# A change to a kernel

A Trainium2 kernel in raw Bass. Each change is traced through the code before it is run; then its result is given, and at the end why.

## The kernel

This version passes the check below. Parts that the changes do not touch are left out, as marked.

~~~python
from contextlib import ExitStack
import concourse.bass as bass
from concourse import mybir
ALU = mybir.AluOpType
ACT = mybir.ActivationFunctionType
AX = mybir.AxisListType
F32 = mybir.dt.float32
F16 = mybir.dt.float16
P = 128
BANK = 512
BIG = 3.0e38
GROUPS = 32
EPS_NORM = 1e-5
def wait(eng, sem, value):
    if isinstance(value, int) and value <= 0:
        return
    eng.wait_ge(sem, value)
def each_row(eng, rows, blk, row):
    n = rows // blk
    row(-1, blk - 1, False, False, True)
    for k in range(blk):
        row(0, k, k > 0, True, True)
    with eng.Fori(1, n - 1) as b:
        for k in range(blk):
            row(b, k, True, True, True)
    for k in range(blk):
        row(n - 1, k, True, True, k < blk - 1)
    row(n, 0, True, False, False)
BY_DVE = {4: (), 8: (4, 5, 6)}
def copied(eng, S, r, h, nh):
    mine = [n for n in range(nh) if (n in BY_DVE[nh]) == (h in BY_DVE[nh])]
    wait(eng, S["ptv" if h in BY_DVE[nh] else "pt"], r * len(mine) + mine.index(h) + 1)
def two_layers(nc, x, ln_w, ln_b, wq0, wk0, wv0, wg0, wb0, wg0_b, wrep, wrep_b,
               pair_bias1, wq1, wk1, wv1, wg1, wg1_b, wo1, bo1, ident, out):
    C, H, W = x.shape
    JT = W // P
    NH0 = wb0.shape[1]
    D0 = wq0.shape[1] // NH0
    NH1 = pair_bias1.shape[0]
    D1 = wq1.shape[1] // NH1
    D = W
    MT = wq0.shape[1] // P
    GS = W // GROUPS
    COUNT = float(C * H * GS)
    SCALE0 = float(D0) ** -0.5
    SCALE1 = float(D1) ** -0.5
    QR = 4
    CH = QR * W
    NCH = H // QR
    PR = 2
    PW = PR * W
    NP = H // PR
    NR1 = C
    BW = 32
    with ExitStack() as ctx:
        def sb(name, shape, dt=F32):
            return ctx.enter_context(nc.sbuf_tensor(name, shape, dt))
        def sem(name):
            return ctx.enter_context(nc.semaphore(name))
        ps = ctx.enter_context(nc.psum_tensor("ps", [P, 8, BANK], F32))
        psS = [ps[:, b, :].rearrange("p (t k) -> p t k", t=JT) for b in (0, 1)]
        psT = [ps[:, b, :].rearrange("p (t j) -> p t j", t=JT) for b in (2, 3)]
        psJ = [ps[:, b, :].rearrange("p (t j) -> p t j", t=2) for b in (4, 5, 6)]
        psO = ps[:, 7, :].rearrange("p (m j) -> p m j", m=2)
        psA = [ps[0:3 * BW, b:b + 2, :] for b in (0, 2)]
        ident_sb = sb("ident_sb", [P, P])
        ones = sb("ones", [P, P])
        wq0_sb, wk0_sb, wv0_sb, wg0_sb = (sb(n, [P, MT * P]) for n in ("wq0_sb", "wk0_sb", "wv0_sb", "wg0_sb"))
        wb0_sb = sb("wb0_sb", [P, BW])
        gb0 = sb("gb0", [P, MT])
        gb1 = sb("gb1", [P, MT])
        rb0 = sb("rb0", [P, 1])
        split0 = {n: sb(f"{n}0_parts", [P, 2, MT * P], F16) for n in "qkvg"}
        split1 = {n: sb(f"{n}1_parts", [P, 2, MT, D], F16) for n in "qkvg"}
        wrep_sb = sb("wrep_sb", [P, MT, C])
        wo1_parts = sb("wo1_parts", [P, 2, MT, D], F16)
        bo1_sb = sb("bo1_sb", [P, JT, D])
        nbias0 = sb("nbias0", [P, NH0, JT, W])
# ... lines 79 to 83 left out
        bias_parts = nc.dram_tensor("bias_parts", [3, NH0, H, W], F32, kind="Internal").ap()
        gsum = sb("gsum", [P, 2, GROUPS])
        gtot = sb("gtot", [P, 2, GROUPS])
        st = sb("st", [P, 8, GROUPS])
        tall = sb("tall", [P, 4])
        mean_r, rstd_r = sb("mean_r", [P, PR, W]), sb("rstd_r", [P, PR, W])
        parts_sb = abuf[:].rearrange("p a n (m t k) -> p a (n m) t k", t=JT, k=W)
        x_in, w_in, b_in, xln, xres, x1 = (
            sb(n, [P, 2, PW]) for n in ("x_in", "w_in", "b_in", "xln", "xres", "x1"))
        wq1_sb, wk1_sb, wv1_sb, wg1_sb = (buf[:, n].rearrange("p (t d) -> p t d", t=MT)
                                          for buf in (w_in, b_in) for n in range(2))
        wo1_sb = xln[:, 1].rearrange("p (t d) -> p t d", t=MT)
        sqr = sb("sqr", [P, PW])
        sum1 = sb("sum1", [P, 2, PW])
        xparts = sb("xparts", [P, 2, 2, PW], F16)
        qk_sb = sb("qk_sb", [P, 4, MT, W], F16)
        HH0, HH1 = P // D0, P // D1
        stacked = sb("stacked", [P, 2, HH1, 2, MT, W], F16)
        stacked1 = stacked[:]
        stacked0 = stacked1.rearrange("p b h s m w -> p b (h s) m w")[:, :, 0:3 * HH0].rearrange(
            "p b (h s) m w -> p b h s m w", s=3)
        th_sb = sb("th_sb", [P, 2, MT, W])
        v_sb = sb("v_sb", [P, 2, JT, MT * P])
        p_sb = sb("p_sb", [P, 4, JT, W])
        pT_sb = sb("pT_sb", [P, NH1, JT, W])
# ... lines 109 to 113 left out
        og_sb = sb("og_sb", [P, MT, W])
        og_parts = sb("og_parts", [P, 2, MT, W], F16)
        late = [pT_sb[:].rearrange("p (a n h) t k -> p a n (h t k)", a=2, n=2)[:, a] for a in range(2)]
        late.append(p_sb[:].rearrange("p (n h) t k -> p n (h t k)", n=2))
        xa, wa, ba = ([abuf[:, a, 0], abuf[:, a, 1], late[a][:, 0], late[a][:, 1]] for a in range(3))
        r_in, xn, r_b, y_sb = (buf[:, n].rearrange("p (b t d) -> p b t d", b=2, t=JT)
                               for buf in (ya, sq) for n in range(2))
        xnT = sb("xnT", [P, 2, MT, W], F16)
        x1_dram = nc.dram_tensor("x1_dram", [C, H, W], F32, kind="Internal").ap()
        sp_seen = sem("sp_seen")
        wb0_in = sem("wb0_in")
        weights_in = sem("weights_in")
        consts_set = sem("consts_set")
        setup_done = sem("setup_done")
        split_step = sem("split_step")
        a_loaded = [sem(f"a_loaded{k}") for k in range(4)]
        a_prod, a_sum, a_sq = sem("a_prod"), sem("a_sum"), sem("a_sq")
        a_mm, a_out = sem("a_mm"), sem("a_out")
        a_stored = [sem("a_stored0"), sem("a_stored1")]
        st_step, st_red, st_mm = sem("st_step"), sem("st_red"), sem("st_mm")
        st_var, st_sqrt = sem("st_var"), sem("st_sqrt")
        parts_in, bias_ready = sem("parts_in"), sem("bias_ready")
        stats_ready = [sem("stats_ready0"), sem("stats_ready1")]
        def layer_sems(n):
            names = ("s", "t", "av", "q", "k", "v", "g", "r", "out", "max", "exp", "qh", "qe", "kh", "ke", "ve", "ge",
                     "pt", "ptv", "den", "wide", "gr", "gate", "oh", "oe", "fin", "xh", "st", "nstep", "ln", "sstep", "res", "xt", "xte", "seen")
            return {k: sem(f"l{n}_{k}") for k in names}
        S0, S1 = layer_sems(0), layer_sems(1)
        l1_stacked = [sem(f"l1_stacked{hh}") for hh in range(P // D1)]
        c_loaded = [sem("c_loaded0"), sem("c_loaded1")]
        c_stored = [sem("c_stored0"), sem("c_stored1")]
        e_loaded = [sem("e_loaded0"), sem("e_loaded1")]
        e_stored = [sem("e_stored0"), sem("e_stored1")]
        def by_pair(a):
            return a.rearrange("c (p r) j -> p c (r j)", r=PR)
        def by_chunk(a):
            return a.rearrange("c (n r) j -> n c (r j)", r=QR)
        x_c, w_c, b_c = by_chunk(x), by_chunk(ln_w), by_chunk(ln_b)
# ... lines 152 to 155 left out
        weight_loads = [
            (ident_sb[:], ident), (wq0_sb[:], wq0), (wk0_sb[:], wk0), (wv0_sb[:], wv0), (wg0_sb[:], wg0),
            (wrep_sb[:], wrep.rearrange("(t p) o -> p t o", p=P)),
            (gb0[:], wg0_b), (gb1[:], wg1_b), (rb0[:], wrep_b),
# ... lines 160 to 167 left out
        WEIGHTS = 16 * len(weight_loads)
        CONSTS = 3
        SETUP_OPS = 4
        block = ctx.enter_context(nc.Block())
        @block.sync
        def _(sp):
            sp.wait_ge(consts_set, 1)
            sp.dma_start(wb0_sb[:, 0:NH0], wb0).then_inc(wb0_in, 16)
            def load_chunk(n, k):
                wait(sp, a_mm, n - 3)
                sp.sem_inc(sp_seen, 1)
                wait(sp, a_sum, n * 2 - 4)
                sp.dma_start(xa[k], x_c[n]).then_inc(a_loaded[k], 16)
                sp.dma_start(wa[k], w_c[n]).then_inc(a_loaded[k], 16)
                sp.dma_start(ba[k], b_c[n]).then_inc(a_loaded[k], 16)
            def store_products(n, par):
                wait(sp, a_out, n + 1)
                for a in range(3):
                    sp.dma_start(parts_c[n, a], prod[a * BW:a * BW + NH0, par]).then_inc(a_stored[par], 16)
# ... lines 187 to 213 left out
            def load_pair(p, par):
                wait(sp, S0["res"], p - 1)
                sp.dma_start(x_in[:, par], x_p[p]).then_inc(c_loaded[par], 16)
                sp.dma_start(w_in[:, par], w_p[p]).then_inc(c_loaded[par], 16)
                sp.dma_start(b_in[:, par], b_p[p]).then_inc(c_loaded[par], 16)
            def store_pair(p, par):
                wait(sp, S0["fin"], p * 2 + 2)
                sp.dma_start(x1_p[p], x1[:, par]).then_inc(c_stored[par], 16)
            def row0(b, k, prv, cur, nxt):
                r = b * 4 + k
                if cur and k % 2 == 0 and not (isinstance(b, int) and b * 2 + k // 2 + 2 >= NP):
                    load_pair(b * 2 + k // 2 + 2, k // 2)
                if nxt:
                    par = (k + 1) % 2
                    sp.wait_ge(S0["qe"], r + 2)
                    for hh in range(HH0):
                        for a in range(2):
                            sp.dma_start(stacked0[a * D0:(a + 1) * D0, par, hh, 0],
                                         qk_sb[hh * D0:(hh + 1) * D0, a]).then_inc(S0["st"], 16)
                    sp.wait_ge(S0["ke"], r + 2)
                    for hh in range(HH0):
                        for a in range(2):
                            sp.dma_start(stacked0[a * D0:(a + 1) * D0, par, hh, 1:3],
                                         qk_sb[hh * D0:(hh + 1) * D0, 2:4]).then_inc(S0["st"], 16)
                if prv and cur and k % 2 == 1 and not (isinstance(b, int) and b * 2 + k // 2 < 1):
                    store_pair(b * 2 + k // 2 - 1, (k // 2 + 1) % 2)
            sp.wait_ge(setup_done, SETUP_OPS)
            load_pair(0, 0)
            load_pair(1, 1)
            each_row(sp, H, 4, row0)
            store_pair(NP - 1, 1)
            for par in range(2):
                sp.wait_ge(c_stored[par], 16 * (NP // 2))
            def load_row(r, par):
                wait(sp, S1["res"], r - 1)
                sp.dma_start(r_in[:, par], x1_l[r]).then_inc(e_loaded[par], 16)
            def store_row(r, par):
                wait(sp, S1["fin"], r + 1)
                sp.dma_start(out_l[r], y_sb[:, par]).then_inc(e_stored[par], 16)
            def row1(b, k, prv, cur, nxt):
# ... lines 254 to 256 left out
                if cur and not (isinstance(r, int) and r + 2 >= NR1):
                    load_row(r + 2, k)
                if nxt:
                    par = (k + 1) % 2
                    sp.wait_ge(S1["ke"], r + 2)
                    for hh in range(HH1):
                        for n in range(HH1):
                            q, k_ = n // 2, 2 + n % 2
                            sp.dma_start(stacked1[n * D1:(n + 1) * D1, par, hh],
                                         qk_sb[hh * D1:(hh + 1) * D1, q:k_ + 1:k_ - q]
                                         ).then_inc(l1_stacked[hh], 16)
            load_row(0, 0)
            load_row(1, 1)
            each_row(sp, NR1, 2, row1)
            store_row(NR1 - 1, 1)
            for par in range(2):
                sp.wait_ge(e_stored[par], 16 * (NR1 // 2))
        @block.gpsimd
        def _(pool):
            nc.gpsimd.memset(wb0_sb[:], 0.0).then_inc(consts_set, 1)
# ... lines 277 to 281 left out
            nc.gpsimd.tensor_scalar(gb1[:], gb1[:], 0.5, 0.0, ALU.mult, ALU.add).then_inc(setup_done, 1)
            nc.gpsimd.tensor_scalar(wv0_sb[:], wv0_sb[:], 0.5, 0.0, ALU.mult, ALU.add).then_inc(split_step, 1)
            nc.gpsimd.tensor_scalar(wv1_sb[:], wv1_sb[:], 0.5, 0.0, ALU.mult, ALU.add).then_inc(split_step, 1)
            pool.wait_ge(split_step, 2)
            whole = [(wq0_sb, split0["q"]), (wk0_sb, split0["k"]), (wv0_sb, split0["v"]), (wg0_sb, split0["g"]),
                     (wq1_sb, split1["q"]), (wk1_sb, split1["k"]), (wv1_sb, split1["v"]), (wg1_sb, split1["g"]),
                     (wo1_sb, wo1_parts)]
# ... lines 289 to 295 left out
            def norm_pair(i, par):
                p = i * 2 + par
                pool.wait_ge(c_loaded[par], i * 48 + 48)
                wait(pool, S0["v"], p * 2 - 2)
                nc.gpsimd.tensor_tensor(xln[:, par], x_in[:, par], mean, ALU.subtract).then_inc(S0["nstep"], 1)
                pool.wait_ge(S0["nstep"], p * 5 + 1)
                nc.gpsimd.tensor_tensor(xln[:, par], xln[:, par], rstd, ALU.mult).then_inc(S0["nstep"], 1)
                pool.wait_ge(S0["nstep"], p * 5 + 2)
                nc.gpsimd.tensor_tensor(xln[:, par], xln[:, par], w_in[:, par], ALU.mult).then_inc(S0["nstep"], 1)
                pool.wait_ge(S0["nstep"], p * 5 + 3)
                nc.gpsimd.tensor_tensor(xln[:, par], xln[:, par], b_in[:, par], ALU.add).then_inc(S0["nstep"], 1)
                pool.wait_ge(S0["nstep"], p * 5 + 4)
                pool.sem_inc(S0["seen"], 1)
                nc.gpsimd.tensor_scalar(xparts[:, par, 0], xln[:, par], 1.0, 0.0, ALU.mult, ALU.add
                                        ).then_inc(S0["nstep"], 1)
                pool.wait_ge(S0["nstep"], p * 5 + 5)
                nc.gpsimd.tensor_tensor(xparts[:, par, 1], xln[:, par], xparts[:, par, 0], ALU.subtract
                                        ).then_inc(S0["ln"], 1)
            def sum_pair(i, par):
                p = i * 2 + par
                wait(pool, S0["fin"], p * 2 + 2)
                wait(pool, S0["sstep"], p * 3)
                nc.gpsimd.tensor_tensor(sqr[:], x1[:, par], x1[:, par], ALU.mult).then_inc(S0["sstep"], 1)
                nc.gpsimd.tensor_tensor(sum1[:, 0], sum1[:, 0], x1[:, par], ALU.add).then_inc(S0["sstep"], 1)
                pool.wait_ge(S0["sstep"], p * 3 + 1)
                nc.gpsimd.tensor_tensor(sum1[:, 1], sum1[:, 1], sqr[:], ALU.add).then_inc(S0["sstep"], 1)
            def residual_pair(i, par):
                p = i * 2 + par
                wait(pool, S0["fin"], p * 2 - 2)
                pool.sem_inc(S0["seen"], 1)
                nc.gpsimd.tensor_scalar(xres[:, par], x_in[:, par], 1.0, rb0[:, 0:1], ALU.mult, ALU.add
                                        ).then_inc(S0["res"], 1)
            pool.wait_ge(stats_ready[0], 1)
            for par in range(2):
# ... lines 330 to 340 left out
            def norm_row(i, par):
                r = i * 2 + par
                pool.wait_ge(e_loaded[par], i * 16 + 16)
                wait(pool, S1["xt"], r - 1)
                nc.gpsimd.tensor_tensor(xn[:, par], r_in[:, par], mean1, ALU.subtract).then_inc(S1["nstep"], 1)
                pool.wait_ge(S1["nstep"], r + 1)
                nc.gpsimd.tensor_tensor(xn[:, par], xn[:, par], rstd1, ALU.mult).then_inc(S1["ln"], 1)
            def residual_row(r, par):
                wait(pool, S1["fin"], r - 1)
                nc.gpsimd.tensor_tensor(r_b[:, par], r_in[:, par], bo1_sb[:], ALU.add).then_inc(S1["res"], 1)
            def split_outputs(r):
                wait(pool, S1["gate"], r + 1)
                pool.sem_inc(S1["seen"], 1)
                nc.gpsimd.tensor_scalar(og_parts[:, 0], og_sb[:], 1.0, 0.0, ALU.mult, ALU.add).then_inc(S1["oh"], 1)
                pool.wait_ge(S1["oh"], r + 1)
                nc.gpsimd.tensor_tensor(og_parts[:, 1], og_sb[:], og_parts[:, 0], ALU.subtract).then_inc(S1["oe"], 1)
            pool.wait_ge(stats_ready[1], 1)
            norm_row(0, 0)
# ... lines 359 to 375 left out
        def _(pe):
            mm = nc.tensor.matmul
            PARTS = ((0, 0), (0, 1), (1, 0))
            def products(i, k):
                n, par = i * 4 + k, k % 2
                wait(pe, a_out, n - 1)
                pe.wait_ge(a_loaded[k], i * 48 + 48)
                pe.wait_ge(a_prod, n + 1)
                for half in range(CH // BANK):
                    cols = slice(half * BANK, (half + 1) * BANK)
                    for a, src in enumerate((ya[:, par], wa[k], ba[k])):
                        last = mm(psA[par][a * BW:(a + 1) * BW, half, :], wb0_sb[:], src[:, cols],
                                  start=True, stop=True)
                last.then_inc(a_mm, 1)
# ... lines 390 to 395 left out
            def totals(k):
                pe.wait_ge(st_red, 2 * k + 2)
                mm(ps[:, 4, 0:2 * GROUPS], ones[:], gsum[:].rearrange("p s g -> p (s g)"),
                   start=True, stop=True).then_inc(st_mm, 1)
            pe.wait_ge(consts_set, CONSTS)
            totals(0)
            pe.wait_ge(weights_in, WEIGHTS)
            pe.wait_ge(setup_done, SETUP_OPS)
            pe.wait_ge(bias_ready, 1)
            def scores0(r, h, par):
                g = r * NH0 + h
                if h == 0:
                    pe.wait_ge(S0["st"], (r + 1) * (16 * 4 * HH0))
                wait(pe, S0["exp"], g * 2 - 2)
                m, hh = h // HH0, h % HH0
                for t in range(JT):
                    for a in range(2):
                        last = mm(psS[h % 2][:, t, :], stacked0[:, par, hh, 0, m, t * P:(t + 1) * P],
                                  stacked0[:, par, hh, 1 + a, m, :], start=(a == 0), stop=(a == 1))
                last.then_inc(S0["s"], 1)
            def scores1(r, h, par):
                g = r * NH1 + h
                m, hh = h % MT, h // MT
                if m == 0:
                    pe.wait_ge(l1_stacked[hh], (r + 1) * (16 * HH1))
                wait(pe, S1["exp"], g * 2 - 2)
                for t in range(JT):
                    last = mm(psS[h % 2][:, t, :], stacked1[:, par, hh, 0, m, t * P:(t + 1) * P],
                              stacked1[:, par, hh, 1, m, :], start=True, stop=True)
                last.then_inc(S1["s"], 1)
            def turn_probs(S, r, h, nh):
                pe.wait_ge(S["exp"], (r * nh + h) * 2 + 2)
                copied(pe, S, r if h >= 2 else r - 1, (h - 2) % nh, nh)
                for t in range(JT):
                    for u in range(JT):
                        last = nc.tensor.transpose(psT[h % 2][:, u, t * P:(t + 1) * P],
                                                   p_sb[:, h % 4, t, u * P:(u + 1) * P], ident_sb[:])
                last.then_inc(S["t"], 1)
            def weigh_values(S, r, half, nh, d, par):
# ... lines 435 to 438 left out
                if half == 0:
                    pe.wait_ge(S["ve"], r + 1)
                    wait(pe, S["gate"], r)
                for u in range(JT):
                    for h in range(first, end):
# ... lines 444 to 447 left out
            def turn_sums(S, r, bank):
                pe.wait_ge(S["wide"], r + 1)
                for m in range(MT):
                    for t in range(JT):
                        last = nc.tensor.transpose(psJ[bank][:, m, t * P:(t + 1) * P],
                                                   rwide[:, t, m * P:(m + 1) * P], ident_sb[:])
                last.then_inc(S["r"], 1)
            def row0(b, k, prv, cur, nxt):
# ... lines 456 to 458 left out
                def project(bank, w):
                    for m in range(MT):
                        for n, (a, c) in enumerate(PARTS):
                            last = mm(psJ[bank][:, m, :], w[:, a, m * P:(m + 1) * P], xr[c],
                                      start=(n == 0), stop=(n == 2))
                    return last
                for h in range(NH0):
                    if nxt and h == 0:
                        if k1 % 2 == 0:
                            pe.wait_ge(S0["ln"], (b + (k == 3)) * 2 + k1 // 2 + 1)
                        wait(pe, S0["ge"], r + 1)
                        project(0, split0["q"]).then_inc(S0["q"], 1)
                        wait(pe, S0["ve"], r + 1)
                        project(1, split0["k"]).then_inc(S0["k"], 1)
                    if cur:
                        scores0(r, h, k % 2)
                    if cur and h >= 2:
                        turn_probs(S0, r, h - 2, NH0)
                    if prv and h < 2:
                        turn_probs(S0, r - 1, h + 2, NH0)
                    if prv and h == 1:
                        weigh_values(S0, r - 1, 0, NH0, D0, (k - 1) % 2)
                        wait(pe, S0["fin"], r - 1)
                        turn_sums(S0, r - 1, 2)
                    if prv and h == 2:
                        weigh_values(S0, r - 1, 1, NH0, D0, (k - 1) % 2)
                    if nxt and h == 2:
                        pe.wait_ge(S0["qe"], r + 2)
                        project(0, split0["g"]).then_inc(S0["g"], 1)
                    if nxt and h == 3:
                        pe.wait_ge(S0["ke"], r + 2)
                        for t in range(JT):
                            for n, (a, c) in enumerate(PARTS):
                                last = mm(psJ[1][:, t, :], xr[a][:, t * P:(t + 1) * P], split0["v"][:, c, :],
                                          start=(n == 0), stop=(n == 2))
                        last.then_inc(S0["v"], 1)
                    if prv and h == 3:
                        pe.wait_ge(S0["gate"], r)
                        for m in range(MT):
                            last = mm(psJ[2][:, 0, :], wrep_sb[:, m, :], og_sb[:, m, :],
# ... lines 499 to 502 left out
            def row1(b, k, prv, cur, nxt):
                r = b * 2 + k
                par = (k + 1) % 2
                def project(bank, w):
                    for m in range(MT):
                        for c in range(MT):
                            for n, (a, e) in enumerate(PARTS):
                                last = mm(psJ[bank][:, m, :], w[:, a, c, m * P:(m + 1) * P], xnT[:, e, c, :],
                                          start=(c + n == 0), stop=(c == MT - 1 and n == 2))
                    return last
                for h in range(NH1):
                    if nxt and h == 0:
                        pe.wait_ge(S1["ln"], r + 2)
                        wait(pe, S1["ge"], r + 1)
                        for m in range(MT):
                            for t in range(JT):
                                last = nc.tensor.transpose(psJ[0][:, m, t * P:(t + 1) * P],
                                                           xn[:, par, t, m * P:(m + 1) * P], ident_sb[:])
                        last.then_inc(S1["xt"], 1)
                    if cur:
                        scores1(r, h, k % 2)
                    if cur and h >= 2:
                        turn_probs(S1, r, h - 2, NH1)
                    if prv and h < 2:
                        turn_probs(S1, r - 1, h + 6, NH1)
                    if prv and h == 0:
                        weigh_values(S1, r - 1, 0, NH1, D1, (k - 1) % 2)
                    if nxt and h == 1:
                        pe.wait_ge(S1["xte"], r + 2)
                        wait(pe, S1["ve"], r + 1)
                        project(1, split1["q"]).then_inc(S1["q"], 1)
                    if nxt and h == 2:
                        project(0, split1["k"]).then_inc(S1["k"], 1)
                    if prv and h == 3:
                        wait(pe, S1["fin"], r - 1)
                        turn_sums(S1, r - 1, 2)
                        weigh_values(S1, r - 1, 1, NH1, D1, (k - 1) % 2)
                    if nxt and h == 4:
                        pe.wait_ge(S1["qe"], r + 2)
                        for t in range(JT):
                            for c in range(MT):
# ... lines 544 to 548 left out
                    if nxt and h == 5:
                        pe.wait_ge(S1["ke"], r + 2)
                        project(0, split1["g"]).then_inc(S1["g"], 1)
                    if prv and h >= 6:
                        pe.wait_ge(S1["oe"], r)
                        t = h - 6
                        for m in range(MT):
# ... lines 556 to 564 left out
        def _(act):
            def chunk(i, k):
                n, par = i * 4 + k, k % 2
                act.wait_ge(a_loaded[k], i * 48 + 48)
                wait(act, a_sum, n * 2)
                nc.scalar.activation(sq[:, par], xa[k], ACT.Square).then_inc(a_sq, 1)
                act.wait_ge(a_mm, n + 1)
                wait(act, a_stored[par], (i * 2 + k // 2) * 48)
                nc.scalar.activation(prod[:, par].rearrange("p (h n) -> p h n", n=BANK), psA[par],
                                     ACT.Copy).then_inc(a_out, 1)
            for k in range(4):
                chunk(0, k)
# ... lines 577 to 579 left out
            def sqrt_of(col, n, count):
                act.wait_ge(st_var, count)
                nc.scalar.activation(st[:, col, 0:n], st[:, col - 1, 0:n], ACT.Sqrt).then_inc(st_sqrt, 1)
            sqrt_of(1, GROUPS, 1)
            sqrt_of(5, 1, 2)
            act.wait_ge(setup_done, SETUP_OPS)
            def exponentials(S, r, h, nh, par):
                act.wait_ge(S["max"], r * nh + h + 1)
                for t in range(JT):
                    nc.scalar.activation(p_sb[:, h % 4, t, :], psS[h % 2][:, t, :], ACT.Exp,
                                         bias=nmax[:, par, 2 * h + t:2 * h + t + 1], scale=-1.0,
                                         accum_out=rsum[:, par, 2 * h + t:2 * h + t + 1]).then_inc(S["exp"], 1)
            def copy_turned(S, g, h):
                act.wait_ge(S["t"], g + 1)
                nc.scalar.activation(pT_sb[:, h], psT[h % 2], ACT.Copy).then_inc(S["pt"], 1)
            def gates(S, r, bank, par, half_bias):
                act.wait_ge(S["g"], r + 1)
                wait(act, S["gr"], r - 1)
                for m in range(MT):
                    last = nc.scalar.activation(th_sb[:, par, m, :], psJ[bank][:, m, :], ACT.Tanh,
                                                bias=half_bias[:, m:m + 1], scale=0.5)
                last.then_inc(S["ge"], 1)
            def row0(b, k, prv, cur, nxt):
                r = b * 4 + k
                par = (k + 1) % 2
                for h in range(NH0):
                    if nxt and h == 0:
                        wait(act, S0["st"], (r + 1) * (16 * 4 * HH0))
                        act.wait_ge(S0["q"], r + 2)
                        nc.scalar.activation(qk_sb[:, 0], psJ[0], ACT.Copy, scale=-SCALE0).then_inc(S0["qh"], 1)
                        act.wait_ge(S0["k"], r + 2)
                        nc.scalar.activation(qk_sb[:, 2], psJ[1], ACT.Copy).then_inc(S0["kh"], 1)
                    if nxt and h == 3:
                        gates(S0, r + 1, 0, par, gb0)
                    if (cur and h >= 2) or (prv and h < 2):
                        copy_turned(S0, r * NH0 + h - 2, (h - 2) % NH0)
                    if cur:
                        exponentials(S0, r, h, NH0, k % 2)
            each_row(act, H, 4, row0)
            sqrt_of(1, GROUPS, 3)
            def row1(b, k, prv, cur, nxt):
                r = b * 2 + k
                par = (k + 1) % 2
                for h in range(NH1):
                    if nxt and h == 0:
                        act.wait_ge(S1["xt"], r + 2)
                        nc.scalar.activation(xnT[:, 0], psJ[0], ACT.Copy).then_inc(S1["xh"], 1)
                    if nxt and h == 2:
                        for hh in range(HH1):
                            wait(act, l1_stacked[hh], (r + 1) * (16 * HH1))
                        act.wait_ge(S1["q"], r + 2)
                        nc.scalar.activation(qk_sb[:, 0], psJ[1], ACT.Copy, scale=-SCALE1).then_inc(S1["qh"], 1)
                    if nxt and h == 3:
                        act.wait_ge(S1["k"], r + 2)
                        nc.scalar.activation(qk_sb[:, 2], psJ[0], ACT.Copy).then_inc(S1["kh"], 1)
                    if (cur and 2 <= h < 6) or (prv and h == 1):
                        copy_turned(S1, r * NH1 + h - 2, (h - 2) % NH1)
                    if nxt and h == 6:
                        gates(S1, r + 1, 0, par, gb1)
                    if cur:
                        exponentials(S1, r, h, NH1, k % 2)
            each_row(act, NR1, 2, row1)
        @block.vector
        def _(dve):
            nc.vector.memset(sum0[:], 0.0).then_inc(a_sum, 2)
            def chunk(i, k):
                n, par = i * 4 + k, k % 2
                dve.wait_ge(a_loaded[k], i * 48 + 48)
                wait(dve, a_mm, n - 1)
                nc.vector.tensor_tensor(ya[:, par], xa[k], wa[k], ALU.mult).then_inc(a_prod, 1)
                dve.wait_ge(a_sum, n * 2 + 2)
                nc.vector.tensor_tensor(sum0[:, 0], sum0[:, 0], xa[k], ALU.add).then_inc(a_sum, 1)
                dve.wait_ge(a_sq, n + 1)
                nc.vector.tensor_tensor(sum0[:, 1], sum0[:, 1], sq[:, par], ALU.add).then_inc(a_sum, 1)
# ... lines 654 to 659 left out
            def then(instruction):
                done[0] += 1
                instruction.then_inc(st_step, 1)
                dve.wait_ge(st_step, done[0])
            v = nc.vector
            mean, ex2, var = st[:, 6, :], st[:, 7, :], st[:, 0, :]
            def inverse_root(col, n, to):
                a, root, t = st[:, col, 0:n], st[:, col + 1, 0:n], st[:, col + 2, 0:n]
                then(v.reciprocal(to, root))
                then(v.tensor_tensor(t, to, to, ALU.mult))
                then(v.tensor_tensor(t, t, a, ALU.mult))
                then(v.tensor_scalar(t, t, -0.5, 1.5, ALU.mult, ALU.add))
                then(v.tensor_tensor(to, to, t, ALU.mult))
            def group_stats(sums, rows, k):
                for s in range(2):
                    v.tensor_reduce(gsum[:, s, :], sums[:, s, :].rearrange("p (r g e) -> p g r e", r=rows, e=GS),
                                    AX.XY, ALU.add).then_inc(st_red, 1)
                dve.wait_ge(st_mm, k + 1)
                then(v.tensor_scalar(st[:, 6:8, :], ps[:, 4, 0:2 * GROUPS].rearrange("p (s g) -> p s g", s=2),
                                     1.0 / COUNT, None, ALU.mult))
                then(v.tensor_tensor(st[:, 3, :], mean, mean, ALU.mult))
                then(v.tensor_tensor(st[:, 3, :], ex2, st[:, 3, :], ALU.subtract))
                then(v.tensor_scalar(st[:, 3, :], st[:, 3, :], 0.0, None, ALU.max))
            dve.wait_ge(a_sum, NCH * 2 + 2)
            group_stats(sum0, QR, 0)
            v.tensor_scalar(var, st[:, 3, :], EPS_NORM, None, ALU.add).then_inc(st_var, 1)
            dve.wait_ge(st_var, 1)
            dve.wait_ge(st_sqrt, 1)
# ... lines 688 to 703 left out
            def spread(r):
                for dst, src in ((mean_r, mean), (rstd_r, gr)):
                    then(v.tensor_copy(dst[:, r, :].rearrange("p (g e) -> p g e", e=GS),
                                       src.unsqueeze(2).to_broadcast([P, GROUPS, GS])))
# ... lines 708 to 722 left out
            def bias_and_max(S, r, h, nh, par, nbias):
                dve.wait_ge(S["s"], r * nh + h + 1)
                dve.sem_inc(S["seen"], 1)
                for t in range(JT):
                    last = v.tensor_tensor_reduce(psS[h % 2][:, t, :], psS[h % 2][:, t, :], nbias[:, h, t, :], 1.0, BIG,
                                           ALU.add, ALU.min, nmax[:, par, 2 * h + t:2 * h + t + 1])
                last.then_inc(S["max"], 1)
            def invert_sums(S, r, nh, par):
                dve.wait_ge(S["exp"], (r + 1) * nh * 2)
                v.reciprocal(rinv[:, 0:nh * JT], rsum[:, par, 0:nh * JT]).then_inc(S["den"], 1)
                dve.wait_ge(S["den"], r + 1)
                v.tensor_copy(rwide[:].rearrange("p t (h e) -> p t h e", h=nh),
                              rinv[:, 0:nh * JT].rearrange("p (h t) -> p t h", t=JT).unsqueeze(3)
                              .to_broadcast([P, JT, nh, MT * P // nh])).then_inc(S["wide"], 1)
            def gates_over_sums(S, r, bank, par):
                dve.wait_ge(S["r"], r + 1)
                dve.wait_ge(S["ge"], r + 1)
                v.scalar_tensor_tensor(out=gr_sb[:].rearrange("p m j -> p (m j)"),
                                       in0=th_sb[:, par].rearrange("p m j -> p (m j)"), scalar=1.0,
                                       in1=psJ[bank].rearrange("p m j -> p (m j)"),
                                       op0=ALU.add, op1=ALU.mult).then_inc(S["gr"], 1)
            def gate_outputs(S, r):
                dve.wait_ge(S["av"], (r + 1) * 2)
                dve.wait_ge(S["gr"], r + 1)
                v.tensor_tensor(og_sb[:], psO, gr_sb[:], ALU.mult).then_inc(S["gate"], 1)
            def copy_values(S, r, bank, par):
                dve.wait_ge(S["v"], r + 1)
                v.tensor_copy(v_sb[:, par], psJ[bank]).then_inc(S["ve"], 1)
            def low_part(dst, high, src, scale, done, sem_low, count):
                dve.wait_ge(done, count)
                v.scalar_tensor_tensor(out=dst.rearrange("p m j -> p (m j)"), in0=src.rearrange("p m j -> p (m j)"),
                                       scalar=scale, in1=high.rearrange("p m j -> p (m j)"),
                                       op0=ALU.mult, op1=ALU.subtract).then_inc(sem_low, 1)
            def row0(b, k, prv, cur, nxt):
                r = b * 4 + k
                par = (k + 1) % 2
                for h in range(NH0):
                    if nxt and h == 0:
                        low_part(qk_sb[:, 1], qk_sb[:, 0], psJ[0], -SCALE0, S0["qh"], S0["qe"], r + 2)
                    if prv and h == 3:
                        gate_outputs(S0, r - 1)
                    if cur:
                        bias_and_max(S0, r, h, NH0, k % 2, nbias0)
                    if prv and h == 0:
                        invert_sums(S0, r - 1, NH0, par)
                    if nxt and h == 0:
                        low_part(qk_sb[:, 3], qk_sb[:, 2], psJ[1], 1.0, S0["kh"], S0["ke"], r + 2)
                    if prv and h == 2:
                        gates_over_sums(S0, r - 1, 2, par)
                    if nxt and h == 3:
                        copy_values(S0, r + 1, 1, par)
                    if prv and h == 3:
                        kp = (k - 1) % 4
                        pair, half = kp // 2, kp % 2
                        dve.wait_ge(S0["out"], r)
                        if half == 0:
                            i = b - (k == 0)
                            dve.wait_ge(S0["res"], i * 2 + pair + 1)
                            wait(dve, S0["sstep"], (i * 2 + pair - 1) * 3)
                            wait(dve, c_stored[pair], i * 16)
                        v.tensor_tensor(x1[:, pair, half * W:(half + 1) * W], psJ[2][:, 0, :],
                                        xres[:, pair, half * W:(half + 1) * W], ALU.add).then_inc(S0["fin"], 1)
            each_row(dve, H, 4, row0)
            dve.wait_ge(S0["sstep"], NP * 3)
            group_stats(sum1, PR, 1)
            v.tensor_scalar(var, st[:, 3, :], EPS_NORM, None, ALU.add).then_inc(st_var, 1)
            dve.wait_ge(st_var, 3)
            dve.wait_ge(st_sqrt, 3)
            inverse_root(0, GROUPS, gr)
            spread(0)
            v.tensor_copy(tall[:, 3:4], gr[:, 0:1]).then_inc(stats_ready[1], 1)
            def row1(b, k, prv, cur, nxt):
                r = b * 2 + k
                par = (k + 1) % 2
                for h in range(NH1):
# ... lines 798 to 800 left out
                        bias_and_max(S1, r, h, NH1, k % 2, nbias1)
                    if nxt and h == 0:
                        low_part(xnT[:, 1], xnT[:, 0], psJ[0], 1.0, S1["xh"], S1["xte"], r + 2)
                    if (cur and h >= 6) or (prv and h == 0):
                        dve.wait_ge(S1["t"], r * NH1 + h - 1)
                        v.tensor_copy(pT_sb[:, (h - 2) % NH1], psT[h % 2]).then_inc(S1["ptv"], 1)
                    if prv and h == 1:
                        invert_sums(S1, r - 1, NH1, par)
                    if nxt and h == 2:
                        low_part(qk_sb[:, 1], qk_sb[:, 0], psJ[1], -SCALE1, S1["qh"], S1["qe"], r + 2)
                    if nxt and h == 3:
                        low_part(qk_sb[:, 3], qk_sb[:, 2], psJ[0], 1.0, S1["kh"], S1["ke"], r + 2)
                    if prv and h == 3:
                        gates_over_sums(S1, r - 1, 2, par)
                    if nxt and h == 5:
                        copy_values(S1, r + 1, 1, par)
                    if prv and h == 7:
                        dve.wait_ge(S1["out"], r)
                        dve.wait_ge(S1["res"], r)
                        wait(dve, e_stored[par], (b - (k == 0)) * 16)
                        v.tensor_tensor(y_sb[:, par], psJ[2], r_b[:, par], ALU.add).then_inc(S1["fin"], 1)
            each_row(dve, NR1, 2, row1)
def kernel(**inputs):
# ... lines 824 to 827 left out
    def a(name):
        return _np.asarray(inputs[name])
    def pairs_first(w):
        return w.reshape(w.shape[0], 4, 2, 32).transpose(0, 2, 1, 3).reshape(w.shape)
    C, H, W = a("x").shape[1:]
# ... lines 833 to 848 left out
    for name, array in given.items():
        array = _np.ascontiguousarray(array)
        arrays[f"in_{name}_dram"] = array
        args.append(nc.dram_tensor(f"in_{name}_dram", array.shape, _mybir.dt.from_np(array.dtype),
                                   kind="ExternalInput").ap())
    args.append(nc.dram_tensor("out_0_dram", (C, H, W), _mybir.dt.float32, kind="ExternalOutput").ap())
# ... lines 855 to 858 left out
~~~

## The check

Each version is built for the chip and then run in the instruction-level simulator with its race detector on. The run must end, and the outputs must be finite and agree with the reference within bounds. A version can fail by a data race, a semaphore race, a deadlock, NaN or inf, wrong values, a read of memory that it has not written, or a refusal by the build. The simulator fills memory that was never written with NaN and refuses most reads of bytes that still belong to an earlier tile. The race detector takes semaphore waits and drains, with what follows from them, as order. Queue order serves between TensorE's matmuls and transposes, except in the row-tile case below; on another engine it does not order a compute instruction's write after an earlier compute instruction's read, whatever the distance. It also counts as data races, when nothing orders them, two engines on one PSUM bank and 32-partition quadrant, reads included; two matmuls from different row tiles of one tiling mode into one bank and quadrant; and two Pool instructions in which different Q7 cores both read or both write the same 16 partitions, the cores being counted from each operand's start partition. A wait on an engine's compute instruction covers its earlier compute instructions. Most reads of SBUF or PSUM bytes last written under another tensor's name are refused, padding included.

## Change 1, to the kernel above

~~~diff
--- before.py
+++ after.py
@@ -65,7 +65,7 @@
         psA = [ps[0:3 * BW, b:b + 2, :] for b in (0, 2)]
         ident_sb = sb("ident_sb", [P, P])
         ones = sb("ones", [P, P])
-        wq0_sb, wk0_sb, wv0_sb, wg0_sb = (sb(n, [P, MT * P]) for n in ("wq0_sb", "wk0_sb", "wv0_sb", "wg0_sb"))
+        wq0_sb, wk0_sb = (sb(n, [P, MT * P]) for n in ("wq0_sb", "wk0_sb"))
         wb0_sb = sb("wb0_sb", [P, BW])
         gb0 = sb("gb0", [P, MT])
         gb1 = sb("gb1", [P, MT])
@@ -92,11 +92,12 @@
             sb(n, [P, 2, PW]) for n in ("x_in", "w_in", "b_in", "xln", "xres", "x1"))
         wq1_sb, wk1_sb, wv1_sb, wg1_sb = (buf[:, n].rearrange("p (t d) -> p t d", t=MT)
                                           for buf in (w_in, b_in) for n in range(2))
+        wv0_sb, wg0_sb = (xln[:, 0, n * MT * P:(n + 1) * MT * P] for n in range(2))
         wo1_sb = xln[:, 1].rearrange("p (t d) -> p t d", t=MT)
         sqr = sb("sqr", [P, PW])
         sum1 = sb("sum1", [P, 2, PW])
         xparts = sb("xparts", [P, 2, 2, PW], F16)
-        qk_sb = sb("qk_sb", [P, 4, MT, W], F16)
+        qk_sb = sb("qk_sb", [P, 2, 4, MT, W], F16)
         HH0, HH1 = P // D0, P // D1
         stacked = sb("stacked", [P, 2, HH1, 2, MT, W], F16)
         stacked1 = stacked[:]
@@ -136,10 +137,11 @@
         stats_ready = [sem("stats_ready0"), sem("stats_ready1")]
         def layer_sems(n):
             names = ("s", "t", "av", "q", "k", "v", "g", "r", "out", "max", "exp", "qh", "qe", "kh", "ke", "ve", "ge",
-                     "pt", "ptv", "den", "wide", "gr", "gate", "oh", "oe", "fin", "xh", "st", "nstep", "ln", "sstep", "res", "xt", "xte", "seen")
+                     "pt", "ptv", "den", "wide", "gr", "gate", "oh", "oe", "fin", "xh", "nstep", "ln", "sstep", "res", "xt", "xte", "seen")
             return {k: sem(f"l{n}_{k}") for k in names}
         S0, S1 = layer_sems(0), layer_sems(1)
-        l1_stacked = [sem(f"l1_stacked{hh}") for hh in range(P // D1)]
+        l0_stacked = [sem(f"l0_stacked{par}") for par in range(2)]
+        l1_stacked = [[sem(f"l1_stacked{par}_{hh}") for hh in range(P // D1)] for par in range(2)]
         c_loaded = [sem("c_loaded0"), sem("c_loaded1")]
         c_stored = [sem("c_stored0"), sem("c_stored1")]
         e_loaded = [sem("e_loaded0"), sem("e_loaded1")]
@@ -229,12 +231,12 @@
                     for hh in range(HH0):
                         for a in range(2):
                             sp.dma_start(stacked0[a * D0:(a + 1) * D0, par, hh, 0],
-                                         qk_sb[hh * D0:(hh + 1) * D0, a]).then_inc(S0["st"], 16)
+                                         qk_sb[hh * D0:(hh + 1) * D0, par, a]).then_inc(l0_stacked[par], 16)
                     sp.wait_ge(S0["ke"], r + 2)
                     for hh in range(HH0):
                         for a in range(2):
                             sp.dma_start(stacked0[a * D0:(a + 1) * D0, par, hh, 1:3],
-                                         qk_sb[hh * D0:(hh + 1) * D0, 2:4]).then_inc(S0["st"], 16)
+                                         qk_sb[hh * D0:(hh + 1) * D0, par, 2:4]).then_inc(l0_stacked[par], 16)
                 if prv and cur and k % 2 == 1 and not (isinstance(b, int) and b * 2 + k // 2 < 1):
                     store_pair(b * 2 + k // 2 - 1, (k // 2 + 1) % 2)
             sp.wait_ge(setup_done, SETUP_OPS)
@@ -263,8 +265,8 @@
                         for n in range(HH1):
                             q, k_ = n // 2, 2 + n % 2
                             sp.dma_start(stacked1[n * D1:(n + 1) * D1, par, hh],
-                                         qk_sb[hh * D1:(hh + 1) * D1, q:k_ + 1:k_ - q]
-                                         ).then_inc(l1_stacked[hh], 16)
+                                         qk_sb[hh * D1:(hh + 1) * D1, par, q:k_ + 1:k_ - q]
+                                         ).then_inc(l1_stacked[par][hh], 16)
             load_row(0, 0)
             load_row(1, 1)
             each_row(sp, NR1, 2, row1)
@@ -402,10 +404,10 @@
             pe.wait_ge(weights_in, WEIGHTS)
             pe.wait_ge(setup_done, SETUP_OPS)
             pe.wait_ge(bias_ready, 1)
-            def scores0(r, h, par):
+            def scores0(r, h, par, nth):
                 g = r * NH0 + h
                 if h == 0:
-                    pe.wait_ge(S0["st"], (r + 1) * (16 * 4 * HH0))
+                    pe.wait_ge(l0_stacked[par], nth * (16 * 4 * HH0))
                 wait(pe, S0["exp"], g * 2 - 2)
                 m, hh = h // HH0, h % HH0
                 for t in range(JT):
@@ -413,11 +415,11 @@
                         last = mm(psS[h % 2][:, t, :], stacked0[:, par, hh, 0, m, t * P:(t + 1) * P],
                                   stacked0[:, par, hh, 1 + a, m, :], start=(a == 0), stop=(a == 1))
                 last.then_inc(S0["s"], 1)
-            def scores1(r, h, par):
+            def scores1(r, h, par, nth):
                 g = r * NH1 + h
                 m, hh = h % MT, h // MT
                 if m == 0:
-                    pe.wait_ge(l1_stacked[hh], (r + 1) * (16 * HH1))
+                    pe.wait_ge(l1_stacked[par][hh], nth * (16 * HH1))
                 wait(pe, S1["exp"], g * 2 - 2)
                 for t in range(JT):
                     last = mm(psS[h % 2][:, t, :], stacked1[:, par, hh, 0, m, t * P:(t + 1) * P],
@@ -471,7 +473,7 @@
                         wait(pe, S0["ve"], r + 1)
                         project(1, split0["k"]).then_inc(S0["k"], 1)
                     if cur:
-                        scores0(r, h, k % 2)
+                        scores0(r, h, k % 2, b * 2 + k // 2 + 1)
                     if cur and h >= 2:
                         turn_probs(S0, r, h - 2, NH0)
                     if prv and h < 2:
@@ -520,7 +522,7 @@
                                                            xn[:, par, t, m * P:(m + 1) * P], ident_sb[:])
                         last.then_inc(S1["xt"], 1)
                     if cur:
-                        scores1(r, h, k % 2)
+                        scores1(r, h, k % 2, b + 1)
                     if cur and h >= 2:
                         turn_probs(S1, r, h - 2, NH1)
                     if prv and h < 2:
@@ -604,11 +606,11 @@
                 par = (k + 1) % 2
                 for h in range(NH0):
                     if nxt and h == 0:
-                        wait(act, S0["st"], (r + 1) * (16 * 4 * HH0))
+                        wait(act, l0_stacked[par], (b * 2 + (k - 1) // 2 + 1) * (16 * 4 * HH0))
                         act.wait_ge(S0["q"], r + 2)
-                        nc.scalar.activation(qk_sb[:, 0], psJ[0], ACT.Copy, scale=-SCALE0).then_inc(S0["qh"], 1)
+                        nc.scalar.activation(qk_sb[:, par, 0], psJ[0], ACT.Copy, scale=-SCALE0).then_inc(S0["qh"], 1)
                         act.wait_ge(S0["k"], r + 2)
-                        nc.scalar.activation(qk_sb[:, 2], psJ[1], ACT.Copy).then_inc(S0["kh"], 1)
+                        nc.scalar.activation(qk_sb[:, par, 2], psJ[1], ACT.Copy).then_inc(S0["kh"], 1)
                     if nxt and h == 3:
                         gates(S0, r + 1, 0, par, gb0)
                     if (cur and h >= 2) or (prv and h < 2):
@@ -626,12 +628,12 @@
                         nc.scalar.activation(xnT[:, 0], psJ[0], ACT.Copy).then_inc(S1["xh"], 1)
                     if nxt and h == 2:
                         for hh in range(HH1):
-                            wait(act, l1_stacked[hh], (r + 1) * (16 * HH1))
+                            wait(act, l1_stacked[par][hh], (b + k) * (16 * HH1))
                         act.wait_ge(S1["q"], r + 2)
-                        nc.scalar.activation(qk_sb[:, 0], psJ[1], ACT.Copy, scale=-SCALE1).then_inc(S1["qh"], 1)
+                        nc.scalar.activation(qk_sb[:, par, 0], psJ[1], ACT.Copy, scale=-SCALE1).then_inc(S1["qh"], 1)
                     if nxt and h == 3:
                         act.wait_ge(S1["k"], r + 2)
-                        nc.scalar.activation(qk_sb[:, 2], psJ[0], ACT.Copy).then_inc(S1["kh"], 1)
+                        nc.scalar.activation(qk_sb[:, par, 2], psJ[0], ACT.Copy).then_inc(S1["kh"], 1)
                     if (cur and 2 <= h < 6) or (prv and h == 1):
                         copy_turned(S1, r * NH1 + h - 2, (h - 2) % NH1)
                     if nxt and h == 6:
@@ -758,7 +760,7 @@
                 par = (k + 1) % 2
                 for h in range(NH0):
                     if nxt and h == 0:
-                        low_part(qk_sb[:, 1], qk_sb[:, 0], psJ[0], -SCALE0, S0["qh"], S0["qe"], r + 2)
+                        low_part(qk_sb[:, par, 1], qk_sb[:, par, 0], psJ[0], -SCALE0, S0["qh"], S0["qe"], r + 2)
                     if prv and h == 3:
                         gate_outputs(S0, r - 1)
                     if cur:
@@ -766,7 +768,7 @@
                     if prv and h == 0:
                         invert_sums(S0, r - 1, NH0, par)
                     if nxt and h == 0:
-                        low_part(qk_sb[:, 3], qk_sb[:, 2], psJ[1], 1.0, S0["kh"], S0["ke"], r + 2)
+                        low_part(qk_sb[:, par, 3], qk_sb[:, par, 2], psJ[1], 1.0, S0["kh"], S0["ke"], r + 2)
                     if prv and h == 2:
                         gates_over_sums(S0, r - 1, 2, par)
                     if nxt and h == 3:
@@ -807,9 +809,9 @@
                     if prv and h == 1:
                         invert_sums(S1, r - 1, NH1, par)
                     if nxt and h == 2:
-                        low_part(qk_sb[:, 1], qk_sb[:, 0], psJ[1], -SCALE1, S1["qh"], S1["qe"], r + 2)
+                        low_part(qk_sb[:, par, 1], qk_sb[:, par, 0], psJ[1], -SCALE1, S1["qh"], S1["qe"], r + 2)
                     if nxt and h == 3:
-                        low_part(qk_sb[:, 3], qk_sb[:, 2], psJ[0], 1.0, S1["kh"], S1["ke"], r + 2)
+                        low_part(qk_sb[:, par, 3], qk_sb[:, par, 2], psJ[0], 1.0, S1["kh"], S1["ke"], r + 2)
                     if prv and h == 3:
                         gates_over_sums(S1, r - 1, 2, par)
                     if nxt and h == 5:
~~~

### Trace

1. The hunks in order.
- Allocations: `wv0_sb` and `wg0_sb` stop being tensors and become views of `xln[:, 0]`. `qk_sb` gains a leading dimension of 2.
- Semaphores: "st" goes. `l0_stacked[2]` arrives, and `l1_stacked` becomes [2][HH1].
- SP: the stacking DMAs of both layers read `qk_sb[..., par, ...]` and increment the per-parity semaphores.
- PE: `scores0` and `scores1` take `nth` and wait on the parity's semaphore.
- ACT: the waits before the q copy use new counts, and the copies write `qk_sb[:, par, 0]` and `[:, par, 2]`.
- DVE: the four `low_part` calls on `qk_sb` index `par`.

2. Shapes. `pairs_first` reshapes to 4·2·32 = 256 columns, so MT = 2. Its factors suggest NH0 = 4 and D0 = 64 (HH0 = 2), with NH1 = 8 and D1 = 32 (HH1 = 4). W = 256 agrees with JT = 2 in the views, and PW = 512. `wv0_sb` is `xln[:, 0, 0:256]` and `wg0_sb` is `xln[:, 0, 256:512]`. `wo1_sb` is `xln[:, 1]`. The three do not overlap.

3. Does the view keep its uses legal? `wv0_sb[:]` is now an AP sliced by `[:]`, as is `wv1_sb[:]` in the next Pool line, also a view. The names are bound before `weight_loads`. The parent tensor is `xln`, so no bytes change tensor name.

4. Does `norm_pair(0, 0)` overwrite `xln[:, 0]` before the split has read `wv0_sb`? Pool queue order does not serve there. `norm_pair` has `pool.wait_ge(c_loaded[par], i * 48 + 48)`, met by DMAs that SP issues after `sp.wait_ge(setup_done, SETUP_OPS)`. The split loop (289–295) is left out, but its list ends with `wo1_sb`, already a view of `xln`, and `wv0_sb` and `wg0_sb` come earlier in that list. PE waits for the same count before it uses the parts. On the printed lines the chain c_loaded ← SP ← setup_done orders the write. The load into `wv0_sb` against the scaling is in a left-out part; its `weights_in` treatment has no reason to change.

5. Space. `qk_sb` goes from 4·2·256·2 = 4096 to 8192 bytes per partition, and two tensors of 1024 bytes go: +2048. The total cannot be formed, since `abuf`, `prod`, `sum0` and others are declared in left-out lines. Semaphores: minus 2, plus 2, plus 4, so +4.

6. Layer 0, ACT. It writes `qk_sb[:, par]` for row r+1, par = (k+1)%2. The earlier readers of that buffer are the DMAs of row r−1. The count is `b * 2 + (k - 1) // 2 + 1` times 128, and each row makes 4·HH0 = 8 DMAs of 16 = 128.
- r = −1 (b=−1, k=3): −2+1+1 = 0, skipped, par 0 unused.
- r = 0: 0 + (−1) + 1 = 0, par 1 unused.
- r = 1 (k=1): 1, par 0, row 0 stacked.
- r = 2 (k=2): 0+0+1 = 1, par 1, row 1 stacked.
- r = 3: 2, par 0, rows 0 and 2.
- r = 4 (b=1, k=0): 2−1+1 = 2, par 1, rows 1 and 3.
- Last block, b = n−1, k = 2: 2n−1, par 1. The rows through 4n−3 of odd parity number 2n−1.

All counts match. ACT therefore writes only after the old readers have landed.

7. Do DVE's writes to `qk_sb[:, par, 1]` and `[:, par, 3]` have that cover? `low_part` has `dve.wait_ge(done, count)` on "qh" or "kh", which follows ACT's wait. DVE's own old reads of `qk_sb[:, par, 0]` precede the old DMAs, which waited for "qe" and "ke". Closed.

8. PE: `nth = b * 2 + k // 2 + 1`. Row 0: 1 on par 0. Row 1: 1 on par 1. Row 2: 2 on par 0. Row 5 (b=1, k=1): 3 on par 1, rows 1, 3, 5. Right.

Can DMAs of row r+2 help meet PE's wait for row r? They need `S0["qe"]` ≥ r+3. That comes from ACT after `S0["q"]` ≥ r+3, incremented by PE in loop row r+1, past the wait. For ACT's own wait at loop row r, the next increments on that parity are row r+1's, which need ACT's copy behind the wait. Neither wait is ambiguous.

9. Is `stacked0[par]` overwritten while PE reads it? The DMA for row r+1 needs "qe" ≥ r+2, hence PE's `project(0, split0["q"])` in loop row r, issued after all scores of row r−1. A wait on PE's instruction covers its earlier ones. Write after write against row r−1's DMAs follows ACT's wait.

10. What did ACT's stronger old wait (all rows through r) also hold back? SP's wait `S0["qe"]` ≥ r+1 could no longer see r+2 early under it; now "qe" may run one row ahead of SP. The increments come from one engine in a fixed order, so ≥ r+1 still means that row's instruction has finished, and the buffer of that row is protected by step 6. "max" already runs ahead like this: `scores0` waits only for `g * 2 - 2`, so DVE may finish h+1 before ACT waits for h. No race arises.

DVE's wait on "qh" cannot be overrun harmfully either: PE waits `S0["qe"]` at h == 2 before the next q projection. `psJ[0]` is guarded by "ge" and "qe", and `psJ[1]` by "ve" and "ke", none of them touched. `th_sb` has its "gr" wait. `v_sb` follows "v", issued after `weigh_values`. `p_sb` and `rsum` follow "max".

11. Layer 1. Each row gives each hh HH1 = 4 DMAs of 16 = 64. ACT waits `(b + k) * 64`: r = −1 gives 0; r = 0 gives 0 on par 1; r = 1 gives 1 on par 0 (row 0); r = 2 gives 1 on par 1 (row 1); r = 3 gives 2 on par 0. PE's `b + 1`: row 0 is 1, row 1 is 1 on par 1, row 3 is 2. All agree. Row r+2's DMAs need "ke" ≥ r+3, and so PE's k projection in loop row r+1, past every wait of row r; the same chain protects `stacked1`. The strides `q:k_ + 1:k_ - q` give (0,2), (0,3), (1,2), (1,3), now on the right axis.

12. Layer change. The first layer 1 write of each half of `qk_sb` follows "q" from PE, which had waited for both `l0_stacked` totals in rows H−2 and H−1. No printed use of "st" remains. No wait cycle appears: every new ACT wait is weaker than the old one, and PE waits for the same DMAs.

13. Weighing. Every new count matches its increments and no fault was followed to an end. The riskiest new access is ACT's write to `qk_sb[:, par, 0]`; `wait(act, l0_stacked[par], (b * 2 + (k - 1) // 2 + 1) * (16 * 4 * HH0))` closes it. What remains uncertain is the unseen space total and the left-out setup lines. The forecast is a pass.

Verdict before the run: it passes the check (chance of passing: 88 in 100).

### Result

The version passed the check.

## Why change 1 passed

A near version failed with a semaphore race:

~~~text
SemaphoreRace: PE (I-1086) waits for semaphore $153 l0_st >= 128, which can be met by SP (I-302) (incremented it to 16), SP (I-303) (incremented it to 32), SP (I-304) (incremented it to 48), SP (I-305) (incremented it to 64), SP (I-307) (incremented it to 80), SP (I-308) (incremented it to 96), SP (I-309) (incremented it to 112), SP (I-310) (incremented it to 128) and also by SP (I-304) (incremented it to 48), SP (I-305) (incremented it to 64), SP (I-307) (incremented it to 80), SP (I-308) (incremented it to 96), SP (I-309) (incremented it to 112), SP (I-310) (incremented it to 128), SP (I-316) (incremented it to 144), SP (I-317) (incremented it to 160): on hardware the wait may pass after e [cut]
~~~

From that version to this one (the hunks that bear on the fault; 4 others are left out):

~~~diff
--- before.py
+++ after.py
@@ -138,8 +138,9 @@
         def layer_sems(n):
             names = ("s", "t", "av", "q", "k", "v", "g", "r", "out", "max", "exp", "qh", "qe", "kh", "ke", "ve", "ge",
-                     "pt", "ptv", "den", "wide", "gr", "gate", "oh", "oe", "fin", "xh", "st", "nstep", "ln", "sstep", "res", "xt", "xte", "seen")
+                     "pt", "ptv", "den", "wide", "gr", "gate", "oh", "oe", "fin", "xh", "nstep", "ln", "sstep", "res", "xt", "xte", "seen")
             return {k: sem(f"l{n}_{k}") for k in names}
         S0, S1 = layer_sems(0), layer_sems(1)
-        l1_stacked = [sem(f"l1_stacked{hh}") for hh in range(P // D1)]
+        l0_stacked = [sem(f"l0_stacked{par}") for par in range(2)]
+        l1_stacked = [[sem(f"l1_stacked{par}_{hh}") for hh in range(P // D1)] for par in range(2)]
         c_loaded = [sem("c_loaded0"), sem("c_loaded1")]
         c_stored = [sem("c_stored0"), sem("c_stored1")]
@@ -231,10 +232,10 @@
                         for a in range(2):
                             sp.dma_start(stacked0[a * D0:(a + 1) * D0, par, hh, 0],
-                                         qk_sb[hh * D0:(hh + 1) * D0, par, a]).then_inc(S0["st"], 16)
+                                         qk_sb[hh * D0:(hh + 1) * D0, par, a]).then_inc(l0_stacked[par], 16)
                     sp.wait_ge(S0["ke"], r + 2)
                     for hh in range(HH0):
                         for a in range(2):
                             sp.dma_start(stacked0[a * D0:(a + 1) * D0, par, hh, 1:3],
-                                         qk_sb[hh * D0:(hh + 1) * D0, par, 2:4]).then_inc(S0["st"], 16)
+                                         qk_sb[hh * D0:(hh + 1) * D0, par, 2:4]).then_inc(l0_stacked[par], 16)
                 if prv and cur and k % 2 == 1 and not (isinstance(b, int) and b * 2 + k // 2 < 1):
                     store_pair(b * 2 + k // 2 - 1, (k // 2 + 1) % 2)
@@ -404,8 +405,8 @@
             pe.wait_ge(setup_done, SETUP_OPS)
             pe.wait_ge(bias_ready, 1)
-            def scores0(r, h, par):
+            def scores0(r, h, par, nth):
                 g = r * NH0 + h
                 if h == 0:
-                    pe.wait_ge(S0["st"], (r + 1) * (16 * 4 * HH0))
+                    pe.wait_ge(l0_stacked[par], nth * (16 * 4 * HH0))
                 wait(pe, S0["exp"], g * 2 - 2)
                 m, hh = h // HH0, h % HH0
@@ -473,5 +474,5 @@
                         project(1, split0["k"]).then_inc(S0["k"], 1)
                     if cur:
-                        scores0(r, h, k % 2)
+                        scores0(r, h, k % 2, b * 2 + k // 2 + 1)
                     if cur and h >= 2:
                         turn_probs(S0, r, h - 2, NH0)
@@ -606,5 +607,5 @@
                 for h in range(NH0):
                     if nxt and h == 0:
-                        wait(act, S0["st"], r * (16 * 4 * HH0))
+                        wait(act, l0_stacked[par], (b * 2 + (k - 1) // 2 + 1) * (16 * 4 * HH0))
                         act.wait_ge(S0["q"], r + 2)
                         nc.scalar.activation(qk_sb[:, par, 0], psJ[0], ACT.Copy, scale=-SCALE0).then_inc(S0["qh"], 1)
~~~

The riskiest place is the count that PE trusts before it reads `stacked0`. `qk_sb` now has two halves, and ACT's copy for row r+1 no longer waits for row r's stacking DMAs, so two rows' DMAs can be in flight at once.

The near version counted both rows on `S0["st"]`, with ACT waiting only for `r * (16 * 4 * HH0)`. For row 0, 8 DMAs of 16 make 128. The message shows PE's wait for 128 met by I-302 to I-305 and I-307 to I-310, or without I-302 and I-303 but with I-316 and I-317: 6 + 2 = 8 again. The last two are likely row 1's. PE could then read an unfinished `stacked0`.

The rule comes from the Trainium skill's DMA page: DMAs in flight that share a semaphore can fill each other's count, so each in-flight slot needs its own. Here `.then_inc(l0_stacked[par], 16)` and `pe.wait_ge(l0_stacked[par], nth * (16 * 4 * HH0))` do that. On one parity, row r+2's DMAs need "qe" ≥ r+3, hence PE's q projection in loop row r+1, behind its wait for row r. Before the change, ACT's wait for `(r + 1) * (16 * 4 * HH0)` kept row r+1's DMAs behind row r's.

On a chip. No chip run of this version is shown, and a pass in the simulator leaves that open.

The trace in hindsight. The forecast was right. Step 8 decided it: nothing can increment one parity's semaphore early, since row r+2's DMAs sit behind PE's wait for row r. Step 6 gives ACT's matching counts; recounted, they hold at r = −1 to 4 and at the last block (2n−1 odd rows through 4n−3). Layer 1's 0, 0, 1, 1, 2 hold too.

Step 8 has one false detail: "qe" does not come from ACT but from DVE's `low_part`, which waits for ACT's "qh"; the chain back to PE's q projection stands. Step 10 named the weakened ACT wait and followed it through "qe", "qh" and the other buffers, but not through the shared count; step 8 covers that danger. Step 2's shapes are inferred, step 4 leans partly on the left-out split loop, and step 5 could not total the space. The pass settles, for the simulator, that the space suffices and that the setup views are ordered.

To carry over. When a staging buffer that DMAs read is doubled and the wait that kept one batch of DMAs in flight is relaxed, check that each half has its own completion semaphore, and that its next increments lie behind the consumer's previous wait or behind the increments which that wait counts.
